# A change to a kernel

A Trainium2 kernel in raw Bass for eight cores. Each change is traced through the code before it is run; then its result is given, and at the end why.

## The inputs

The reference program's inputs, by name, type and shape, before any split over the cores:

~~~text
L0_attn_x: float32 [4, 4096, 1024]
L0_attn_qW: float32 [4, 256, 256]
L0_attn_qb: float32 [4, 256]
L0_attn_kW: float32 [4, 256, 256]
L0_attn_kb: float32 [4, 256]
L0_attn_vW: float32 [4, 256, 256]
L0_attn_vb: float32 [4, 256]
L0_attn_oW: float32 [4, 256, 256]
L0_attn_ob: float32 [4, 256]
L0_attn_J: float32 [1024]
L0_ffn_weight: float32 [1024, 1024]
L0_ffn_bias: float32 [1024]
L1_attn_Wq: float32 [1024, 1024]
L1_attn_bq: float32 [1024]
L1_attn_Wk: float32 [1024, 128]
L1_attn_bk: float32 [128]
L1_attn_Wv: float32 [1024, 128]
L1_attn_bv: float32 [128]
L1_attn_Wo: float32 [1024, 1024]
L1_attn_bo: float32 [1024]
L1_ffn_W_r: float32 [1024, 1024]
L1_ffn_W_k: float32 [1024, 1024]
L1_ffn_W_v: float32 [1024, 1024]
L1_ffn_mu_r: float32 [1024]
L1_ffn_mu_k: float32 [1024]
~~~

## The kernel

This version passes the check below. Parts that the changes do not touch are left out, as marked.

~~~python
import numpy as np
import ml_dtypes
import contextlib
import concourse.bass as bass
import concourse.mybir as mybir
from concourse.bass_utils import run_bass_kernel_spmd
F32 = mybir.dt.float32
BF16 = mybir.dt.bfloat16
F32R = mybir.dt.float32r
I32 = mybir.dt.int32
AF = mybir.ActivationFunctionType
ALU = mybir.AluOpType
AX = mybir.AxisListType
MAGIC = float(np.float32(1.5 * 2 ** 23))
D = 1024
SEQ = 4096
SPAN = 2176
NSL = SPAN // 128
QUAT_TAB = {
    (0, 0): (0, 1), (0, 1): (1, -1), (0, 2): (2, -1), (0, 3): (3, -1),
    (1, 0): (1, 1), (1, 1): (0, 1), (1, 2): (3, -1), (1, 3): (2, 1),
    (2, 0): (2, 1), (2, 1): (3, 1), (2, 2): (0, 1), (2, 3): (1, -1),
    (3, 0): (3, 1), (3, 1): (2, -1), (3, 2): (1, 1), (3, 3): (0, 1),
}
BIAS_SGN = np.array([[1, -1, -1, -1], [1, 1, 1, -1], [1, -1, 1, 1], [1, 1, -1, 1]],
                    np.float32)
TILES = [(2048, 128), (0, 512), (512, 512), (1024, 512), (1536, 512)]
NT = len(TILES)
STEPS = [(T, c, hh, s) for T, (a, w) in enumerate(TILES) for c in range(8) for hh in (0, 1)
         for s in range(16 * w // 512)]
NST = len(STEPS)
SPP = [32 * w // 512 for a, w in TILES]
BASE = [sum(8 * SPP[t] for t in range(T)) for T in range(NT + 1)]
HSP = [16 * w // 512 for a, w in TILES]
HEADS = [(T, c, hh) for T in range(NT) for c in range(8) for hh in (0, 1)]
HBASE = [BASE[T] + (2 * c + hh) * HSP[T] for T, c, hh in HEADS]
RING = 6
VS = 66 * 16
def q_tile(i):
    return (i + 1) % NT
def a_units():
    out = []
    for i in range(8):
        out += [("k", i, 0), ("k", i, 1), ("v", i, 0), ("v", i, 1)]
        if i < NT:
            out += [("q", i, 0), ("q", i, 1)]
    return out
def b_plan():
    plan = {e: {} for e in ("pe", "dve", "act", "pool", "sp")}
    def put(e, it, *what):
        plan[e].setdefault(it, []).append(what)
    def phase(T, p):
        return BASE[T] + 16 * p
    def half(at, name, T, j, nh):
        ic = 0
        for p, n in ((1, 1), (2, 1), (3, 1), (4, 1), (5, 2), (6, 2)):
            put("pe", at + 5 + 2 * p, name, T, j, nh, ic, ic + n)
            ic += n
        put("dve", at + 18, "z1" if name == "o" else "z2", T, j, nh)
    def first(T, R, j, p):
        put("pool", phase(R, p) + 1, "xb", T, j)
        for nh in range(2):
            half(phase(R, p + nh), "o", T, j, nh)
        put("dve", phase(R, p + 1) + 18.5, "st1", T, j)
        put("act", phase(R, p + 2) + 6, "r1", T, j)
        put("dve", phase(R, p + 2) + 9, "n1", T, j)
    def quantised(T, j, a, b):
        put("dve", a, "qa", T, j)
        put("dve", b, "qb", T, j)
        put("sp", b + 4, "t", T, j)
        if T != "w":
            put("pool", b + 6, "xf", T, j)
    def second(T, R, j, p, st, r, n, y):
        for nh in range(2):
            half(phase(R, p + nh), "f", T, j, nh)
        put("dve", st, "st2", T, j)
        put("act", r, "r2", T, j)
        put("dve", n, "n2", T, j)
        put("sp", y, "y2", T, j)
    for k in range(8):
        a = (20, 44)[k] if k < 2 else phase(1, k - 2) + 5
        quantised("w", k, a, a + 0.5)
        put("sp", a - 60 if k > 3 else 0, "fw", k)
    put("sp", phase(1, 6), "fwst")
    for nh in range(2):
        put("sp", phase(1, 6) + 1 + nh, "wld", 0, "o", nh)
        put("sp", phase(1, 8 + nh) + 19, "wld", 0, "f", nh)
        put("sp", phase(1, 12 + nh) + 19, "wld", 1, "o", nh)
    put("sp", phase(1, 3), "xld", 0, 0)
    first(0, 1, 0, 8)
    quantised(0, 0, phase(1, 10) + 10, phase(1, 11) + 6)
    second(0, 1, 0, 12, phase(1, 13) + 18.5, phase(1, 14) + 6, phase(1, 14) + 9, phase(1, 14) + 12)
    for j in range(4):
        put("sp", phase(1, 14) + 13 if j == 0 else phase(1, 8) + j, "xld", 1, j)
    for R in range(2, NT):
        T = R - 1
        for j in range(4):
            first(T, R, j, 2 * j)
            quantised(T, j, phase(R, 2 * j + 5) + 6, phase(R, 2 * j + 6) + 6)
            at = phase(R, 10 + 2 * j)
            end = R == NT - 1 and j == 3
            second(T, R, j, 8 + 2 * j, phase(R, 9 + 2 * j) + 18.5, *((at + 3, at + 5, at + 6) if end else
                                                                      (at + 6, at + 9, at + 12)))
            put("sp", at + (7 if end else 16), "xld", R, j)
        for nh in range(2):
            put("sp", phase(R, 6 + nh) + 19, "wld", T, "f", nh)
            put("sp", phase(R, 14 + nh) + 19, "wld", R, "o", nh)
    L = NT - 1
    B = BASE[L]
    put("pool", B + 100, "w1qkv")
    put("sp", B + 220, "x2", 4)
    for i in range(2):
        put("sp", B + 230, "x2", i)
    E = NST + 8
    put("sp", E, "wld", L, "f")
    put("sp", E + 1, "x2", 2)
    put("pool", E + 1, "wk")
    put("pool", E + 24, "w1o")
    put("pool", E + 75, "wr")
    def prep(i, at):
        for n, e in enumerate(at):
            put("pe", e, "pre", *i, n)
            put("dve" if n == 1 else "act", e + 0.5, "prev", *i, n)
    def last(j, o, z1, n1, q, z2, n2):
        put("pool", NST - 8 + 2 * j, "xb", L, j)
        for i in range(8):
            put("pe", o + 0.1 * i, "o", L, j, i // 4, 2 * (i % 4), 2 * (i % 4) + 2)
        for nh in range(2):
            put("dve", z1 + 0.1 * nh, "z1", L, j, nh)
        put("dve", z1 + 0.2, "st1", L, j)
        put("act", z1 + 2.6, "r1", L, j)
        put("dve", n1, "n1", L, j)
        put("dve", q, "qa", L, j)
        put("dve", q + 0.1, "qb", L, j)
        put("pool", q + 8, "xf", L, j)
        put("pe", q + 8.6, "t", L, j)
        put("act", q + 9.2, "tev", L, j)
        for i in range(8):
            put("pe", q + 10.4 + 0.1 * i, "f", L, j, i // 4, 2 * (i % 4), 2 * (i % 4) + 2)
        for nh in range(2):
            put("dve", z2 + 0.1 * nh, "z2", L, j, nh)
        put("dve", z2 + 0.2, "st2", L, j)
        put("act", z2 + 3, "r2", L, j)
        put("dve", n2, "n2", L, j)
        put("sp", n2, "y2", L, j)
    last(0, E + 5, E + 8.6, E + 15.2, E + 24.2, E + 42.4, E + 54)
    last(1, E + 9, E + 12.2, E + 19.2, E + 33.8, E + 55, E + 66.6)
    last(2, E + 14, E + 16.2, E + 23.2, E + 45.4, E + 67.6, E + 70.6)
    last(3, E + 18, E + 20.2, E + 32.8, E + 58, E + 71.6, E + 76)
    prep((4, -1), [E + 0.5 * n for n in range(10)])
    prep((0, -1), [E + e for e in (13.5, 17.5, 21.7, 23.5, 25.3, 27, 28.8, 30.6, 32.4, 38)])
    prep((1, -1), [E + 40 + 2.1 * n for n in range(10)])
    prep((2, -1), [E + 62.1 + 1.8 * n for n in range(10)])
    for j in range(4):
        e = E + 80 + 5 * j
        put("pe", e, "yt", L, j)
        put("act", e + 0.4, "yte", L, j)
        prep((3, j), [e + 0.5 + 0.45 * n for n in range(10)])
    whole = {"pe": NST + 8, "dve": NST + 13, "act": NST, "pool": 0, "sp": NST + 8}
    for e in plan:
        seq = {}
# ... lines 162 to 165 left out
PAIR_AT = {"s": 0.0, "mx": 0.4, "ex": 1.38, "tp": 2.22, "pt": 2.93}
HALF_AT = {"pv": (10.29, 10.12), "na": (11.35, 10.59), "o": (13.86, 14.07), "z3": (14.17, 14.65),
           "r": (20.53, 19.33), "sga": (20.92, 21.67), "k": (22.42, 22.64), "relu": (23.77, 23.78),
           "sq": (24.72, 26.66), "v": (25.96, 24.89), "u": (25.64, 24.58)}
CHUNK_AT = {"resl": 4.9, "res": 6.08, "at": 11.44, "ate": 12.72, "st3": 14.91, "r3": 15.7, "n3": 15.16,
            "xt": 15.24, "xte": 16.27, "mix": 21.45, "sg1": 22.91, "sg2": 25.29, "z4": 29.48, "st4": 32.47,
            "r4": 34.6, "n4": 38.02, "st": 33.83}
ENGINE = {"pe": ("s", "tp", "pv", "at", "o", "xt", "r", "k", "v"),
          "dve": ("mx", "na", "z3", "st3", "n3", "u", "st4", "n4"),
          "act": ("ex", "ate", "r3", "xte", "sga", "sg1", "sg2", "relu", "r4"),
          "pool": ("resl", "res", "mix", "sq", "z4"), "sp": ("st",)}
def c_plan():
    plan = {}
    for e, names in ENGINE.items():
        seq = []
        for t in range(NSL):
            for name in names:
# ... lines 183 to 186 left out
                else:
                    seq.append((8 * t + CHUNK_AT[name], name, t))
            seq += [(8 * t + p + PAIR_AT["pt"], "pt", t, p) for p in range(8) if e == ("act" if p % 2 else "dve")]
        plan[e] = [w[1:] for w in sorted(seq)]
    return plan
class Counts:
    def __init__(self, nc, stack, known):
        self.nc, self.stack, self.known = nc, stack, known
        self.handles, self.n, self.value = {}, {}, {}
    def handle(self, sem):
        if sem not in self.handles:
            self.handles[sem] = self.stack.enter_context(self.nc.semaphore("S_" + sem))
            self.n[sem] = 0
        return self.handles[sem]
    def up(self, sem, *key, by=1):
        h = self.handle(sem)
        self.n[sem] += by
        self.value[(sem,) + key] = self.n[sem]
        return h, by
    def at(self, sem, *key):
        if self.known and (sem,) + key not in self.known:
            raise KeyError((sem,) + key)
        return self.handle(sem), self.known.get((sem,) + key, 1)
def build_program(known):
    nc = bass.Bass("TRN2", target_bir_lowering=False, dynamic_dma_scratch_size=8192)
    def din(name, shape, dt=F32):
        return nc.dram_tensor(name, shape, dt, kind="ExternalInput").ap()
    XF = din("XF", [D, SEQ])
    XST = din("XST", [SPAN, D])
    QW = din("QW", [4, 256, 256]); QB4 = din("QB4", [128, 8])
    KW = din("KW", [4, 256, 256]); KB4 = din("KB4", [128, 8])
    KWS = din("KWS", [4, 256, 256]); KB4S = din("KB4S", [128, 8])
    VW = din("VW", [4, 256, 256]); VBI = din("VBI", [1, D])
    OW = din("OW", [4, 256, 256]); OBI = din("OBI", [1, D])
    JV = din("JV", [128, 8])
    FW = din("FW", [D, D]); FB = din("FB", [1, D])
# ... lines 223 to 226 left out
    WRT = din("WRT", [D, D]); WKT = din("WKT", [D, D]); WVT = din("WVT", [D, D])
    MUR = din("MUR", [128, 8]); MUK = din("MUK", [128, 8])
    BANDM = din("BANDM", [128, 384], BF16)
    IDENT = din("IDENT", [128, 128])
    QD = nc.dram_tensor("QD", [8, 128, SPAN], BF16, kind="Internal").ap()
    WOD = nc.dram_tensor("WOD", [128, 8 * D], BF16, kind="Internal").ap()
    FWD = nc.dram_tensor("FWD", [128, 8 * D], BF16, kind="Internal").ap()
    OBD = nc.dram_tensor("OBD", [1, D], F32, kind="Internal").ap()
    SUMD = nc.dram_tensor("SUMD", [16 * NT, 512], F32, kind="Internal").ap()
    Y2SP = nc.dram_tensor("Y2SP", [SPAN, D], BF16, kind="Internal").ap()
    YOUT = nc.dram_tensor("YOUT", [SPAN, D], F32, kind="ExternalOutput").ap()
    stack = contextlib.ExitStack()
    with (
        nc.sbuf_tensor("TY2", [128, 20000], F32) as TY2t,
        nc.sbuf_tensor("TY3", [128, 19456], F32) as TY3t,
        nc.sbuf_tensor("TE", [128, 20480], BF16) as TEt,
        nc.sbuf_tensor("TX", [128, 5120], F32) as TXt,
        nc.sbuf_tensor("BIASB", [128, 64], F32) as BIASB_t,
        nc.sbuf_tensor("SMALL", [128, 192], F32) as SMALL_t,
        nc.sbuf_tensor("IDB", [128, 128], BF16) as IDB_t,
        nc.psum_tensor("PALL", [128, 4096], F32) as PALL_t,
        stack,
        nc.Block() as block,
    ):
        C = Counts(nc, stack, known)
        up, at = C.up, C.at
        TY2 = TY2t.ap(); TY3 = TY3t.ap(); TE = TEt.ap(); TX = TXt.ap()
        BIASB = BIASB_t.ap(); SMALL = SMALL_t.ap(); PALL = PALL_t.ap(); IDB = IDB_t.ap()
        def bview(t, byte_off, cols):
            return t.bitcast(BF16)[:, byte_off // 2:byte_off // 2 + cols]
        def fview(t, byte_off, cols):
            return t.bitcast(F32)[:, byte_off // 4:byte_off // 4 + cols]
        def PB(b, a, n, dt=None):
            if dt is not None:
                return PALL.bitcast(dt)[:, 1024 * b + a: 1024 * b + a + n]
            return PALL[:, 512 * b + a: 512 * b + a + n]
        def KB(c, a, n, p0=0, np_=128):
            return TY3.bitcast(BF16)[p0:p0 + np_, c * SEQ + a:c * SEQ + a + n]
        VALL = bview(TY2, 0, 32 * VS + 64)
        def VB(sub, a):
            return VALL[:, sub * VS:sub * VS + VS].rearrange("p (h d) -> p h d", d=66)[:, a // 64:a // 64 + 8, 0:64]
        def ONES(sub):
            return VALL[:, sub * VS:sub * VS + VS].rearrange("p (h d) -> p h d", d=66)[:, :, 64:66]
        def VONE(sub, h):
            return VALL[:, sub * VS + 66 * h:sub * VS + 66 * h + 128]
        def KTB(sgn, w, ih, half):
            a = (0 if sgn > 0 else 2048) + (w * 2 + ih) * 256 + half * 128
            return bview(TE, 24576, 4096)[:, a:a + 128]
        def QTB(sgn, w, ih, half):
            a = (0 if sgn > 0 else 2048) + (w * 2 + ih) * 256 + half * 128
            return bview(TE, 32768, 4096)[:, a:a + 128]
        VWB = bview(TE, 0, 8 * D)
        VPOS = bview(TY2, 61440, 2048)
        OPOS = bview(TY2, 57344, 2048)
        def OSTG(comp):
            return bview(TY2, 40960 + comp * 4096, 2048)
        VBST = fview(TY2, 36864, 1024)
        OBST = fview(TY2, 32768, 1024)
        OBROW = fview(TY2, 28672, 1024)
        def XA(p, c, a, n):
            if p == 0:
                return bview(TE, 16384, 4096)[:, c * 512 + a:c * 512 + a + n]
            return bview(TY3, 65536, 4096)[:, c * 512 + a:c * 512 + a + n]
        def SQ(h, j, n):
            return TX[:, h * 2048 + j * 512:h * 2048 + j * 512 + n]
        VBB = TX[:, 4096:5120]
        ONEF = TX[:, 0:128]
        def QS(h, j, n):
            return bview(TY2, 67712 + h * 4096, 2048)[:, j * 512:j * 512 + n]
        WB = bview(TE, 0, 8 * D)
        def EXPS(m):
            return bview(TE, 16384, RING * 1024)[:, (m % RING) * 1024:(m % RING + 1) * 1024]
        OBB = fview(TE, 28672, 1024)
        def QB(g, w, p0=0, np_=128):
            return TE[p0:p0 + np_, 16384 + g % 4 * 512:16384 + g % 4 * 512 + w]
        def Z(j):
            return TX[:, (j % 4) * 1024:(j % 4 + 1) * 1024]
        FBB = TX[:, 4096:5120]
        def ATT(T, c):
            k = (8 * T + c - 8) % 12 * 512 if T else 4096 + 128 * c
            return bview(TY3, 65536, 6144)[:, k:k + TILES[T][1]]
        SHIFT = BIASB[:, 59:60]
        TQ = fview(TY2, 67712, 512)
        MQ = fview(TY2, 69760, 512)
        XD = bview(TY2, 71808, 1024)
        def NUM1(T, c):
            return fview(TY2, 75904 + (0 if T else c % 4 * 512), TILES[T][1])
        def DEN1(T, c):
            return fview(TY2, 77952 + (0 if T else c % 4 * 512), TILES[T][1])
        def XDT(T, j):
            return bview(TE, 38912, 1024) if T < NT - 1 and j % 2 else bview(TY2, 73856, 1024)
        def Y2O(T, j):
            return bview(TE, 36864, 1024) if T < NT - 1 else bview(TY2, 51200 + 2048 * j, 1024)
        def TEV(T):
            return "teva" if T == NT - 1 else "tdm"
        def read(T):
            return "tmm" if T == NT - 1 else "tdm"
        def PBANK(T, nh):
            return 4 + nh if T == NT - 1 else 7 - nh
        def HEND(T, c, hh):
            return BASE[T] + (2 * c + hh + 1) * HSP[T] - 1
        FWB = bview(TY2, 34816, 8 * D)
        def WFF(T):
            return WB if T < NT - 1 else FWB
# ... lines 331 to 333 left out
        XLAST = bview(TY3, 20480, D)
        B1VB = fview(TY3, 22528, 128)
        def X2(i, ic, a, n):
            t = bview(TY3, 24576 + 8192 * i, 4096) if i < 4 else XLAST
            w = 512 if i < 4 else 128
            return t[:, ic * w + a:ic * w + a + n]
        def K1(a, n, p0=0, np_=128):
            return TY3.bitcast(BF16)[p0:p0 + np_, 28672 + a:28672 + a + n]
        def V1(kc, n=1):
            return bview(TE, 32768 + kc * 256, n * 128)
        def Q1(c, a, n, p0=0, np_=128):
            return TY2.bitcast(BF16)[p0:p0 + np_, c * SPAN + a:c * SPAN + a + n]
        W1OB = bview(TE, 0, 8 * D)
        WRB = bview(TY2, 34816, 8 * D)
        WKB = bview(TE, 16384, 8 * D)
        WVB = bview(TY3, 0, 8 * D)
        def PT(t, p):
            return bview(TY2, 51200 + ((8 * t + p) % 9) * 1536, 768)
        def PX(t, p):
            return bview(TY3, 24576 + (p % 4) * 1536, 768)
        def Z3(t):
            return fview(TY3, 30720 + (t % 2) * 4096, D)
        def X3(t):
            return bview(TY3, 38912 + (t % 4) * 2048, D)
        def Z4(t):
            return fview(TY3, 47104 + (t % 2) * 4096, D)
# ... lines 360 to 362 left out
        def X3T(t):
            return bview(TY3, 65536 + (t % 2) * 2064, 1032).rearrange("p (c x) -> p c x", x=129)
        XR = bview(TY3, 69664, D)
        BAND = bview(TY3, 71712, 384)
        def EDGES(hh):
            return bview(TY3, 71712 + 128 * hh, 512).rearrange("p (x c) -> p x c", c=256)[64 * hh:64 * hh + 64, :, 0:64]
        MU = fview(TY3, 72480, 16)
        def DEN(t, a, n):
            return SMALL[:, (t % 2) * 16 + a:(t % 2) * 16 + a + n]
        def NEGM(t, a, n):
            return SMALL[:, 32 + (t % 2) * 16 + a:32 + (t % 2) * 16 + a + n]
        UNITS = a_units()
        NU = len(UNITS)
        UIDX = {u: i for i, u in enumerate(UNITS)}
        BP = b_plan()
        PREP = [(i, -1, oc) for i in (4, 0, 1, 2) for oc in range(10)]
# ... lines 379 to 381 left out
        def part_of(i, j):
            return (0, TILES[q_tile(i)][1]) if j < 0 else (128 * j, 128)
        def readout(w):
            return ("yte",) + w[:2] if w[2] == "yt" else ("prevv" if w[2] == 1 else "prev",) + w
        CP = c_plan()
        tbank = {w: n % 2 for n, w in enumerate(w for w in CP["pe"] if w[0] in ("tp", "at", "xt"))}
        LASTB = (NT - 1, TILES[-1][1] // 128 - 1)
        def prev_chunk(T, j):
            if T == "w":
                return ("w", j - 1) if j else None
            if j:
                return (T, j - 1)
            return (T - 1, TILES[T - 1][1] // 128 - 1) if T else ("w", 7)
        @block.sync
        def _(y):
            y.dma_start(out=SMALL[:, 0:8], in_=JV).then_inc(*up("jload", by=16))
            y.dma_start(out=SMALL[:, 8:16], in_=KB4).then_inc(*up("kb4", by=16))
            y.dma_start(out=SMALL[:, 48:56], in_=KB4S).then_inc(*up("kb4s", by=16))
            y.dma_start(out=VBST, in_=VBI.broadcast_to([128, D])).then_inc(*up("vbst", by=16))
            y.dma_start(out=SMALL[:, 16:24], in_=QB4).then_inc(*up("qb4", by=16))
            y.dma_start(out=OBST, in_=OBI.broadcast_to([128, D])).then_inc(*up("obst", by=16))
            for comp in range(4):
# ... lines 404 to 414 left out
            def q_load(g):
                T, c, hh = HEADS[g]
                a, w = TILES[T]
                for p in (0, 64):
                    y.dma_start(out=QB(g, w, p, 64), in_=QD[c, 64 * hh:64 * hh + 64, a:a + w]
                                ).then_inc(*up("ql%d" % (g % 4), g, by=16))
# ... lines 421 to 431 left out
            def beside(it):
                for name, *k in BP["sp"].get(it, ()):
                    if name == "fw":
                        if k[0] >= 4:
                            y.wait_ge(*at("quant", "w", k[0] - 4))
                        y.dma_start(out=Z(k[0]), in_=FW[128 * k[0]:128 * k[0] + 128, :]
                                    ).then_inc(*up("zl%d" % (k[0] % 4), "w", k[0], by=16))
                    elif name == "t":
                        T, j = k
                        y.wait_ge(*at("quant", T, j))
                        if T == "w":
                            dst = WB.rearrange("p (c o) -> p c o", o=D)[:, :, 128 * j:128 * j + 128]
                        else:
                            dst = XDT(T, j).rearrange("p (c o) -> p c o", o=128)
                            if j >= 2 or T >= 2:
                                y.wait_ge(*at("fmm", *((T, j - 2) if j >= 2 else (T - 1, j + 2)), 1))
                            elif T == 1 and j == 0:
                                y.wait_ge(*at("fmm", 0, 0, 1))
                        y.dma_start_transpose(dst, XD).then_inc(*up("tdm", T, j, by=16))
                    elif name == "fwst":
                        y.wait_ge(*at("tdm", "w", 7))
                        y.dma_start(out=FWD, in_=WB).then_inc(*up("fwst", by=16))
                    elif name == "wld":
                        T, which, *nh = k
                        y.wait_ge(*at("fwst"))
                        wide = [f.rearrange("p (c n) -> p c n", n=D) for f in (WFF(T), WOD, FWD)]
                        if which == "o":
                            cols = slice(512 * nh[0], 512 * nh[0] + 512)
                            y.wait_ge(*at("wost"))
                            if T:
                                y.wait_ge(*at("fmm", T - 1, TILES[T - 1][1] // 128 - 1, nh[0]))
                            y.dma_start(out=WB.rearrange("p (c n) -> p c n", n=D)[:, :, cols], in_=wide[1][:, :, cols]
                                        ).then_inc(*up("wld%d" % nh[0], T, which, by=16))
                        else:
                            y.wait_ge(*(at("omm", T, TILES[T][1] // 128 - 1, nh[0]) if T < NT - 1 else at("pv", NST - 1)))
                            for n in nh or (0, 1):
                                cols = slice(512 * n, 512 * n + 512)
                                y.dma_start(out=wide[0][:, :, cols], in_=wide[2][:, :, cols]
                                            ).then_inc(*up("wld%d" % n, T, which, by=16))
                    elif name == "xld":
                        T, j = k
                        if T > 1 or T == 1 and j == 0:
                            y.wait_ge(*at("y2sp", T - 1, j))
                        else:
                            y.wait_ge(*at("quant", "w", 4 + j))
                        r0 = TILES[T][0] + 128 * j
                        y.dma_start(out=Z(j), in_=XST[r0:r0 + 128, :]).then_inc(*up("zl%d" % j, T, j, by=16))
                    elif name == "y2":
                        T, j = k
                        r0 = TILES[T][0] + 128 * j
                        y.wait_ge(*at("n2", T, j))
                        y.dma_start(out=Y2SP[r0:r0 + 128, :], in_=Y2O(T, j)).then_inc(*up("y2sp", T, j, by=16))
                    elif name == "x2":
                        i, = k
                        a, w = TILES[q_tile(i)]
                        y.wait_ge(*at("y2sp", q_tile(i), w // 128 - 1))
                        y.wait_ge(*at("sc", BASE[4] + (4 + i if i < 4 else 3) * SPP[4] - 1))
                        y.dma_start_transpose((bview(TY3, 24576 + 8192 * i, 4096) if i < 4 else XLAST
                                               ).rearrange("p (c n) -> p c n", n=w), Y2SP[a:a + w, :]
                                              ).then_inc(*up("x2_%d" % i, by=16))
# ... lines 492 to 527 left out
        def _(g):
            def table(dst, W_ap, sem):
                g.dma_start(out=dst.rearrange("p (w h c) -> p w h c", h=2, c=256),
                            in_=W_ap.rearrange("w (h p) c -> p w h c", p=128)).then_inc(*up(sem, by=16))
            def x_load(i):
                src = XF[:, 512 * i:512 * i + 512].rearrange("(c p) n -> p c n", p=128)
                dst = (bview(TE, 16384, 4096) if i % 2 == 0 else bview(TY3, 65536, 4096)
                       ).rearrange("p (c n) -> p c n", n=512)
                if i >= 2:
                    kind = ("q" if i - 2 < NT else "v", i - 2, 1)
                    g.wait_ge(*at("amm", UIDX[kind], 3))
                for c in range(0, 8, 4):
                    g.dma_start(out=dst[:, c:c + 4, :], in_=src[:, c:c + 4, :]).then_inc(*up("x%d" % (i % 2), i, by=16))
# ... lines 541 to 548 left out
            for w in range(4):
                for ob in range(4):
                    d_, s_ = OBROW[0:1, ob * 256:(ob + 1) * 256], OBST[0:1, w * 256:(w + 1) * 256]
                    sgn = float(BIAS_SGN[ob, w])
                    if w == 0:
                        op = g.tensor_scalar(d_, s_, sgn, None, ALU.mult)
                    else:
                        if ob == 0:
                            g.wait_ge(*at("obw", w - 1))
                        op = g.tensor_tensor(d_, d_, s_, ALU.add if sgn > 0 else ALU.subtract)
                op.then_inc(*(up("obw", w) if w < 3 else up("obrow")))
            for i in range(2, 8):
                if i == 5:
                    g.wait_ge(*at("amm", UIDX[("k", 3, 1)], 3))
                    table(bview(TE, 24576, 2048), KWS, "kpos2")
                x_load(i)
            def weight(dst, W_ap, sem):
                g.dma_start(out=dst.rearrange("p (c n) -> p c n", c=8), in_=W_ap.rearrange("(c p) n -> p c n", p=128)
                            ).then_inc(*up(sem, by=16))
            def beside(it):
                for name, *k in BP["pool"].get(it, ()):
                    if name == "xb":
                        T, j = k
                        g.wait_ge(*at("obb"))
                        g.wait_ge(*at("zl%d" % j, T, j))
                        g.tensor_tensor(Z(j), Z(j), OBB, ALU.add).then_inc(*up("xb", T, j))
                    elif name == "xf":
                        T, j = k
                        g.wait_ge(*at("fbb"))
                        g.wait_ge(*at("quant", T, j))
                        g.tensor_tensor(Z(j), Z(j), FBB, ALU.add).then_inc(*up("xf", T, j))
                    elif name == "w1qkv":
                        g.wait_ge(*at("sc", BASE[4] + 2 * SPP[4] - 1))
                        weight(W1QB, W1Q, "w1q")
                        g.wait_ge(*at("sc", BASE[4] + 3 * SPP[4] - 1))
                        weight(W1KB, W1K, "w1k")
                        weight(W1VB, W1V, "w1v")
                        g.dma_start(out=B1VB, in_=B1V.broadcast_to([128, 128])).then_inc(*up("b1v", by=16))
                    elif name == "w1o":
                        g.wait_ge(*at("omm", NT - 1, 3, 1))
                        weight(W1OB, W1O, "w1o")
                    elif name == "wk":
                        g.wait_ge(*at("pv", NST - 1))
                        g.wait_ge(*at("xb", NT - 1, 3))
                        weight(WKB, WKT, "wk")
                    else:
                        g.wait_ge(*at("fmm", NT - 1, 3, 1))
                        weight(WRB, WRT, "wr")
            for it in BP["pool"]:
                beside(it)
            g.wait_ge(*at("y2sp", *LASTB))
            g.wait_ge(*at("pre", *PREP[-1]))
            weight(WVB, WVT, "wv")
            g.memset(X3T(1)[:, :, 128:129], 0.0).then_inc(*up("x3zero"))
            for name, t, *k in CP["pool"]:
                if name == "resl":
                    if t >= 2:
# ... lines 606 to 609 left out
                elif name == "res":
                    g.wait_ge(*at("b1o"))
                    g.wait_ge(*at("resl%d" % (t % 2), t))
                    g.tensor_tensor(Z3(t), Z3(t), B1BB, ALU.add).then_inc(*up("res", t))
                elif name == "mix":
                    new, old = X3T(t)[:, :, 1:129], X3T(t)[:, :, 0:128]
# ... lines 616 to 625 left out
                    for i, (dst, name_) in enumerate(((XR, "rmm"), (XK, "kmm"))):
# ... lines 627 to 633 left out
                        g.wait_ge(*at("mixm", t, i))
                        g.tensor_tensor(dst.rearrange("p (c x) -> p c x", x=128), m3, old, ALU.add
                                        ).then_inc(*up("mix", t, i))
                elif name == "sq":
# ... lines 638 to 644 left out
                else:
                    g.wait_ge(*at("u", t, 0))
                    g.wait_ge(*at("u", t, 1))
                    g.tensor_tensor(Z4(t), Z4(t), X3(t), ALU.add).then_inc(*up("z4", t))
        @block.scalar
        def _(s):
            s.wait_ge(*at("jred"))
            s.activation(SMALL[:, 32:40], SMALL[:, 24:32], AF.Sin, accum_out=SMALL[:, 40:41]).then_inc(*up("sin"))
            for u, (kind, i, h) in enumerate(UNITS):
                if kind == "v":
                    continue
                n = 512 if kind == "k" else TILES[q_tile(i)][1]
                col = 0 if kind == "q" else 8 if i < 4 else 42
                for j in range(4):
                    oc = h + 2 * j
                    s.wait_ge(*at("amm", u, j))
                    if j == 0:
                        s.wait_ge(*at("bias"))
                        if u >= 2:
                            before = [w for w in range(u) if UNITS[w][0] != "v" and UNITS[w][2] == h][-1]
                            s.wait_ge(*at("aev", before, 3))
                    s.activation(SQ(h, j, n), PB(4 * (u % 2) + j, 0, n), AF.Square,
                                 bias=BIASB[:, col + oc:col + oc + 1]).then_inc(*up("sq", u, j))
                s.wait_ge(*at("ssum", u))
                s.activation(SQ(h, 0, n), SQ(h, 0, n), AF.Ln, bias=BIASB[:, 62:63]).then_inc(*up("sqln", u))
                s.wait_ge(*at("sqln", u))
                s.activation(SQ(h, 0, n), SQ(h, 0, n), AF.Exp, scale=-0.5).then_inc(*up("rn", u))
            def rstd_b(name, T, j):
                base = 96 + 16 * j if name == "r1" else 160
                var = SMALL[:, base + 13:base + 14]
                s.wait_ge(*at(name + "v", T, j))
                s.activation(var, var, AF.Ln, bias=BIASB[:, 61:62]).then_inc(*up(name + "ln", T, j))
                s.wait_ge(*at(name + "ln", T, j))
                s.activation(var, var, AF.Exp, scale=-0.5).then_inc(*up(name, T, j))
            def beside(it):
                for name, T, j, *k in BP["act"].get(it, ()):
                    if name in ("r1", "r2"):
                        rstd_b(name, T, j)
                        continue
                    if name == "tev":
                        s.wait_ge(*at("tmm", T, j))
                        s.wait_ge(*at("fmm", *prev_chunk(T, j), 1))
                        s.activation(XDT(T, j), PB(4, 0, 1024, BF16), AF.Copy).then_inc(*up("teva", T, j))
                        continue
                    if name == "yte":
                        s.wait_ge(*at("yt", T, j))
                        s.activation(bview(TY3, 24576 + 8192 * 3, 4096).rearrange("p (c n) -> p c n", n=512)
                                     [:, :, 128 * j:128 * j + 128],
                                     PB(pbank[(T, j, "yt")], 0, 1024, BF16).rearrange("p (c n) -> p c n", n=128),
                                     AF.Copy).then_inc(*up("yte", T, j))
                        continue
                    oc, = k
                    x, w = part_of(T, j)
                    a = TILES[q_tile(T)][0] + x
                    s.wait_ge(*at("pre", T, j, oc))
                    s.wait_ge(*at("b1"))
                    if oc == 0:
                        dst, col = K1(128 + a, w), 40
                    else:
                        dst, col = Q1(oc - 2, a, w), 30 + oc
                        if (T, j, oc) == PREP[2]:
                            s.wait_ge(*at("hd", NT - 1, 7, 1))
                    s.activation(dst, PB(pbank[(T, j, oc)], 0, w), AF.Identity, bias=BIASB[:, col:col + 1]
                                 ).then_inc(*up("prev", T, j, oc))
            s.wait_ge(*at("cv"))
            s.activation(BIASB[:, 59:60], BIASB[:, 63:64], AF.Exp).then_inc(*up("shift"))
            for m in range(NST):
                beside(m)
                s.wait_ge(*at("sc", m))
                if m >= RING:
                    s.wait_ge(*at("pv", (m - RING) | 1))
                s.activation(EXPS(m), PB(2 * (m % 3), 0, 1024), AF.Exp, scale=0.125).then_inc(*up("exp", m))
            for it in BP["act"]:
                if it >= NST:
                    beside(it)
            s.wait_ge(*at("y2sp", *LASTB))
            for name, t, *k in CP["act"]:
                if name == "ex":
                    p, = k
                    s.wait_ge(*at("mx", t, p))
                    for hh in (0, 1):
                        c = 2 * p + hh
                        if hh == 0 and 8 * t + p >= 4:
                            s.wait_ge(*at("tp", t if p > 3 else t - 1, (p - 4) % 8))
                        op = s.activation(PX(t, p)[:, hh * 384:hh * 384 + 384], PB(2 * (p % 2) + hh, 0, 384), AF.Exp,
                                          bias=NEGM(t, c, 1), scale=1.0, accum_out=DEN(t, 8 * hh + p, 1))
                    op.then_inc(*up("ex", t, p))
# ... lines 732 to 751 left out
                elif name == "sga":
                    nh, = k
                    s.wait_ge(*at("rmm", t, nh))
                    if t:
                        s.wait_ge(*at("sg2", t - 1))
                    s.activation(EX[:, 512 * nh:512 * nh + 512], PB(6 + nh, 0, 512), AF.Exp, scale=-1.0
                                 ).then_inc(*up("sga", t, nh))
                elif name == "sg1":
                    s.wait_ge(*at("sga", t, 0))
                    s.wait_ge(*at("sga", t, 1))
                    s.activation(EX, EX, AF.Ln, bias=BIASB[:, 60:61]).then_inc(*up("sg1", t))
                elif name == "sg2":
                    s.wait_ge(*at("sg1", t))
                    if t:
                        s.wait_ge(*at("u", t - 1, 0))
                        s.wait_ge(*at("u", t - 1, 1))
                    s.activation(SG, EX, AF.Exp, scale=-1.0).then_inc(*up("sg2", t))
                elif name == "relu":
                    nh, = k
# ... lines 771 to 774 left out
                else:
                    col = 141 if name == "r3" else 157
                    var = SMALL[:, col:col + 1]
                    s.wait_ge(*at(name + "v", t))
                    s.activation(var, var, AF.Ln, bias=BIASB[:, 61:62]).then_inc(*up(name + "ln", t))
                    s.wait_ge(*at(name + "ln", t))
                    s.activation(var, var, AF.Exp, scale=-0.5).then_inc(*up(name, t))
        @block.vector
        def _(v):
            def chain(op):
                op.then_inc(*up("dv", C.n.get("dv", 0)))
                v.wait_ge(C.handle("dv"), C.n["dv"])
            v.memset(BIASB[:, 62:63], 1e-6)
            v.memset(BIASB[:, 61:62], 1e-5)
            v.memset(BIASB[:, 60:61], 1.0)
            v.memset(ONEF, 1.0).then_inc(*up("vset"))
            v.wait_ge(*at("jload"))
            chain(v.tensor_scalar(SMALL[:, 24:32], SMALL[:, 0:8], float(1 / (2 * np.pi)), MAGIC, ALU.mult, ALU.add))
            chain(v.tensor_scalar(SMALL[:, 24:32], SMALL[:, 24:32], MAGIC, None, ALU.subtract))
            v.scalar_tensor_tensor(SMALL[:, 24:32], SMALL[:, 24:32], float(-2 * np.pi), SMALL[:, 0:8], ALU.mult, ALU.add
                                   ).then_inc(*up("jred"))
            v.wait_ge(*at("kpos"))
            v.tensor_scalar(bview(TE, 28672, 2048), bview(TE, 24576, 2048), -1.0, None, ALU.mult).then_inc(*up("kneg", 0))
            def bias_cols(col, src):
                for w in range(4):
                    for ob in range(4):
                        d_ = BIASB[:, col + 2 * ob:col + 2 * ob + 2]
                        s_ = SMALL[:, src + 2 * w:src + 2 * w + 2]
                        sgn = float(BIAS_SGN[ob, w])
                        if w == 0:
                            op = v.tensor_scalar(d_, s_, sgn, None, ALU.mult)
                        else:
                            op = v.tensor_tensor(d_, d_, s_, ALU.add if sgn > 0 else ALU.subtract)
                    if w < 3:
                        chain(op)
# ... lines 810 to 814 left out
            v.wait_ge(*at("qb4"))
            bias_cols(0, 16).then_inc(*up("bias"))
            v.wait_ge(*at("vbst"))
            for w in range(4):
                for ob in range(4):
                    d_, s_ = VBB[:, ob * 256:(ob + 1) * 256], VBST[:, w * 256:(w + 1) * 256]
                    sgn = float(BIAS_SGN[ob, w])
                    if w == 0:
                        op = v.tensor_scalar(d_, s_, sgn, None, ALU.mult)
                    else:
                        op = v.tensor_tensor(d_, d_, s_, ALU.add if sgn > 0 else ALU.subtract)
                chain(op)
            v.wait_ge(*at("csum"))
            v.tensor_scalar(BIASB[:, 63:64], PB(4, 0, 1), 0.1 / 1024.0, None, ALU.mult).then_inc(*up("cv"))
            def big_weight(dst, pos, comp):
                for ob in range(4):
                    w_idx, sgn = QUAT_TAB[(ob, comp)]
                    op = v.tensor_scalar(dst.rearrange("p (h c) -> p h c", c=D)[:, :, ob * 256:(ob + 1) * 256],
                                         pos[:, w_idx * 512:(w_idx + 1) * 512].rearrange("p (h c) -> p h c", c=256),
                                         float(sgn), None, ALU.mult)
                return op
            v.wait_ge(*at("vpos"))
            for comp in range(4):
                big_weight(VWB[:, comp * 2048:(comp + 1) * 2048], VPOS, comp).then_inc(*up("vwb", comp))
            v.wait_ge(*at("qpos"))
            v.tensor_scalar(bview(TE, 36864, 2048), bview(TE, 32768, 2048), -1.0, None, ALU.mult).then_inc(*up("qneg"))
            for u, (kind, i, h) in enumerate(UNITS):
                if kind == "v":
# ... lines 843 to 870 left out
                v.wait_ge(*at("sq", u, 1))
                v.tensor_tensor(SQ(h, 0, n), SQ(h, 0, n), SQ(h, 1, n), ALU.add).then_inc(*up("s01", u))
                v.wait_ge(*at("sq", u, 3))
                v.tensor_tensor(SQ(h, 2, n), SQ(h, 2, n), SQ(h, 3, n), ALU.add).then_inc(*up("s23", u))
                v.wait_ge(*at("s01", u))
                v.wait_ge(*at("s23", u))
                v.tensor_tensor(SQ(h, 0, n), SQ(h, 0, n), SQ(h, 2, n), ALU.add).then_inc(*up("ssum", u))
                v.wait_ge(*at("rn", u))
                if kind == "q" and i:
                    v.wait_ge(*at("qst%d" % h, i - 1))
                for j in range(4):
                    oc = h + 2 * j
                    dst = KB(oc, 512 * i, n) if kind == "k" else QS(h, j, n)
                    v.scalar_tensor_tensor(dst, PB(4 * (u % 2) + j, 0, n), BIASB[:, col + oc:col + oc + 1], SQ(h, 0, n),
                                           ALU.add, ALU.mult).then_inc(*up("aev", u, j))
            def quant(T, j, nh):
                z = Z(j)
# ... lines 888 to 915 left out
            def add_half(name, T, j, nh, mm, base_ready):
                zh = Z(j)[:, nh * 512:nh * 512 + 512]
                v.wait_ge(*at(*base_ready))
                v.wait_ge(*at(mm, T, j, nh))
                v.tensor_tensor(zh, PB(PBANK(T, nh), 0, 512), zh, ALU.add).then_inc(*up(name, T, j, nh))
            def stats(name, T, j, base, done):
                for nh in range(2):
                    v.wait_ge(*at(name, T, j, nh))
                    op = v.bn_stats(SMALL[:, base + 6 * nh:base + 6 * nh + 6], Z(j)[:, nh * 512:nh * 512 + 512])
                chain(op)
                v.bn_aggr(SMALL[:, base + 12:base + 14], SMALL[:, base:base + 12]).then_inc(*up(done, T, j))
            def beside(it):
                for name, T, j, *k in BP["dve"].get(it, ()):
                    if name in ("qa", "qb"):
                        quant(T, j, 0 if name == "qa" else 1)
                    elif name == "z1":
                        add_half("z1", T, j, k[0], "omm", ("xb", T, j))
                    elif name == "st1":
                        stats("z1", T, j, 96 + 16 * j, "r1v")
                    elif name == "n1":
                        v.wait_ge(*at("r1", T, j))
                        v.tensor_scalar(Z(j), Z(j), SMALL[:, 108 + 16 * j:109 + 16 * j],
                                        SMALL[:, 109 + 16 * j:110 + 16 * j], ALU.subtract, ALU.mult
                                        ).then_inc(*up("n1", T, j))
                    elif name == "z2":
                        add_half("z2", T, j, k[0], "fmm", ("xf", T, j))
                    elif name == "st2":
                        stats("z2", T, j, 160, "r2v")
                    elif name == "prev":
                        x, w = part_of(T, j)
                        if (T, j, 1) == PREP[1]:
                            v.wait_ge(*at("sc", NST - 1))
                            v.wait_ge(*at("y2sp", NT - 2, 3))
                            v.memset(K1(0, 128), 0.0)
                            v.memset(K1(128 + SPAN, 128), 0.0)
                            v.memset(V1(0), 0.0)
                            v.memset(V1(1 + NSL), 0.0).then_inc(*up("pads"))
                            v.wait_ge(*at("b1v"))
                        v.wait_ge(*at("pre", T, j, 1))
                        v.tensor_tensor(V1(1 + 4 * T + x // 128, w // 128).rearrange("p (c d) -> p c d", d=128),
                                        PB(pbank[(T, j, 1)], 0, w).rearrange("p (c d) -> p c d", d=128),
                                        B1VB.unsqueeze(1).broadcast_to([128, w // 128, 128]), ALU.add
                                        ).then_inc(*up("prevv", T, j, 1))
                    elif name == "n2":
                        v.wait_ge(*at("r2", T, j))
                        if T < NT - 1 and prev_chunk(T, j)[0] != "w":
                            v.wait_ge(*at("y2sp", *prev_chunk(T, j)))
                        v.tensor_scalar(Y2O(T, j), Z(j), SMALL[:, 172:173], SMALL[:, 173:174], ALU.subtract, ALU.mult
                                        ).then_inc(*up("n2", T, j))
            def head_out(T, c, hh):
                w = TILES[T][1]
                lo = 64 * hh
                v.wait_ge(*at("shift"))
                v.wait_ge(*at("pv", HEND(T, c, hh)))
                v.tensor_scalar(DEN1(T, c)[lo:lo + 1, :], PB(6 + hh, 0, w)[64:65, :], SHIFT[64:65, :], None, ALU.mult
                                ).then_inc(*up("den", T, c, hh))
                v.tensor_scalar(NUM1(T, c)[lo:lo + 64, :], PB(6 + hh, 0, w)[0:64, :], SHIFT[0:64, :], None, ALU.mult
                                ).then_inc(*up("hd", T, c, hh))
            def pair_out(T, c):
# ... lines 975 to 978 left out
                DN = DEN1(T, c)
# ... lines 980 to 999 left out
            NA_FIRST = 0 if HALF_AT["na"][0] < HALF_AT["na"][1] else 1
            for name, t, *k in CP["dve"]:
# ... lines 1002 to 1028 left out
                elif name == "z3":
# ... lines 1030 to 1032 left out
                    v.wait_ge(*at("omm1", t, nh))
                    v.tensor_tensor(zh, PB(6 + nh, 0, 512), zh, ALU.add).then_inc(*up("z3", t, nh))
                elif name in ("st3", "st4"):
                    z, base = (Z3(t), 128) if name == "st3" else (Z4(t), 144)
# ... lines 1037 to 1069 left out
        def _(t):
            t.wait_ge(*at("sin"))
            t.wait_ge(*at("vset"))
            t.matmul(PB(4, 0, 1), ONEF, SMALL[:, 40:41], start=True, stop=True).then_inc(*up("csum"))
            for u, (kind, i, h) in enumerate(UNITS):
                n = TILES[q_tile(i)][1] if kind == "q" else 512
# ... lines 1076 to 1102 left out
            def free(b):
                if bank[b]:
                    t.wait_ge(*at(*bank[b]))
# ... lines 1106 to 1138 left out
            def product(name, T, j, nh, ics, lhs, weight, done):
                b = PBANK(T, nh)
                if ics[0] == 0:
                    free(b)
                for ic in range(*ics):
                    op = t.matmul(PB(b, 0, 512), lhs(ic), weight[:, ic * D + nh * 512:ic * D + nh * 512 + 512],
                                  start=(ic == 0), stop=(ic == 7))
                if ics[1] == 8:
                    op.then_inc(*up(name, T, j, nh))
                    bank[b] = (done, T, j, nh)
            def beside(it):
                for name, T, j, *part in BP["pe"].get(it, ()):
                    if name == "o":
                        nh, *ics = part
                        if ics[0] == 0:
                            t.wait_ge(*at("wld%d" % nh, T, "o"))
                            t.wait_ge(*at("att", T, 7))
                        product("omm", T, j, nh, ics, lambda ic: ATT(T, ic)[:, 128 * j:128 * j + 128], WB, "z1")
                    elif name == "t":
                        t.wait_ge(*at("quant", T, j))
                        t.wait_ge(*at("idb"))
                        free(4)
                        for c in range(8):
                            op = t.transpose(PB(4, c * 128, 128, BF16), XD[:, c * 128:c * 128 + 128], IDB)
                        op.then_inc(*up("tmm", T, j))
                        bank[4] = (TEV(T), T, j)
                    elif name == "yt":
                        n = PREP.index((T, j, "yt"))
                        t.wait_ge(*at("n2", T, j))
                        t.wait_ge(*at(*readout(PREP[n - 4])))
                        for c in range(8):
                            op = t.transpose(PB(pbank[PREP[n]], c * 128, 128, BF16), Y2O(T, j)[:, c * 128:c * 128 + 128],
                                             IDB)
                        op.then_inc(*up("yt", T, j))
                    elif name == "pre":
                        oc, = part
                        n = PREP.index((T, j, oc))
                        if oc == 0:
                            t.wait_ge(*(at("x2_%d" % T) if j < 0 else at("yte", NT - 1, j)))
                        if n < 3:
                            t.wait_ge(*at(("w1k", "w1v", "w1q")[oc]))
                        if n >= 4:
                            t.wait_ge(*at(*readout(PREP[n - 4])))
                        elif n == 0:
                            t.wait_ge(*at("exp", NST - 1))
                        a, w = part_of(T, j)
                        dst = PB(pbank[PREP[n]], 0, w)
                        for x in range(0, w, 128 if oc == 1 else w):
                            for ic in range(8):
                                if oc == 1:
                                    op = t.matmul(dst[:, x:x + 128], X2(T, ic, a + x, 128),
                                                  W1VB[:, 128 * ic:128 * ic + 128], start=(ic == 0), stop=(ic == 7))
                                else:
                                    lhsT = (W1KB[:, 128 * ic:128 * ic + 128] if oc == 0 else
                                            W1QB[:, D * ic + 128 * (oc - 2):D * ic + 128 * (oc - 1)])
                                    op = t.matmul(dst, lhsT, X2(T, ic, a, w), start=(ic == 0), stop=(ic == 7))
                        op.then_inc(*up("pre", T, j, oc))
                    else:
                        nh, *ics = part
                        if ics[0] == 0:
                            t.wait_ge(*at("wld%d" % nh, T, "f"))
                            t.wait_ge(*at(TEV(T), T, j))
                        product("fmm", T, j, nh, ics, lambda ic: XDT(T, j)[:, 128 * ic:128 * ic + 128], WFF(T), "z2")
# ... lines 1202 to 1220 left out
            def square(name, t_, nh, lhs, weight, done):
                free(6 + nh)
                for ic in range(8):
                    op = t.matmul(PB(6 + nh, 0, 512), lhs[:, 128 * ic:128 * ic + 128],
                                  weight[:, ic * D + nh * 512:ic * D + nh * 512 + 512], start=(ic == 0), stop=(ic == 7))
                op.then_inc(*up(name, t_, nh))
                bank[6 + nh] = done
# ... lines 1228 to 1314 left out
def build():
    return build_program(build_program({})[1])[0]
# ... lines 1317 to 1364 left out
def out_slice(core):
    return (0, 0, SEQ - SPAN + 129) if core % 2 == 0 else (129, SEQ - SPAN + 129, SPAN - 129)
def kernel(**inputs):
    nc = build()
    in_maps = [make_inputs(c, inputs) for c in range(8)]
    res = run_bass_kernel_spmd(nc, in_maps, core_ids=list(range(8)))
    out = np.empty((4, SEQ, D), np.float32)
    for c in range(8):
        l0, g0, n = out_slice(c)
        out[c // 2, g0:g0 + n] = res.results[c]["YOUT"][l0:l0 + n]
    return out
~~~

## The check

Each version is built for the chip and then run in the instruction-level simulator with its race detector on. The run must end, and the outputs must be finite and agree with the reference within bounds. A version can fail by a data race, a semaphore race, a deadlock, NaN or inf, wrong values, a read of memory that it has not written, or a refusal by the build. The simulator fills memory that was never written with NaN and refuses most reads of bytes that still belong to an earlier tile.

## Change 1, to the kernel above

~~~diff
--- before.py
+++ after.py
@@ -62,7 +62,7 @@
         for nh in range(2):
             half(phase(R, p + nh), "o", T, j, nh)
         put("dve", phase(R, p + 1) + 18.5, "st1", T, j)
-        put("act", phase(R, p + 2) + 6, "r1", T, j)
+        put("pool", phase(R, p + 2) + 6, "r1", T, j)
         put("dve", phase(R, p + 2) + 9, "n1", T, j)
     def quantised(T, j, a, b):
         put("dve", a, "qa", T, j)
@@ -74,7 +74,7 @@
         for nh in range(2):
             half(phase(R, p + nh), "f", T, j, nh)
         put("dve", st, "st2", T, j)
-        put("act", r, "r2", T, j)
+        put("pool", r, "r2", T, j)
         put("dve", n, "n2", T, j)
         put("sp", y, "y2", T, j)
     for k in range(8):
@@ -128,7 +128,7 @@
         for nh in range(2):
             put("dve", z1 + 0.1 * nh, "z1", L, j, nh)
         put("dve", z1 + 0.2, "st1", L, j)
-        put("act", z1 + 2.6, "r1", L, j)
+        put("pool", z1 + 2.6, "r1", L, j)
         put("dve", n1, "n1", L, j)
         put("dve", q, "qa", L, j)
         put("dve", q + 0.1, "qb", L, j)
@@ -140,7 +140,7 @@
         for nh in range(2):
             put("dve", z2 + 0.1 * nh, "z2", L, j, nh)
         put("dve", z2 + 0.2, "st2", L, j)
-        put("act", z2 + 3, "r2", L, j)
+        put("pool", z2 + 3, "r2", L, j)
         put("dve", n2, "n2", L, j)
         put("sp", n2, "y2", L, j)
     last(0, E + 5, E + 8.6, E + 15.2, E + 24.2, E + 42.4, E + 54)
@@ -567,7 +567,15 @@
                             ).then_inc(*up(sem, by=16))
             def beside(it):
                 for name, *k in BP["pool"].get(it, ()):
-                    if name == "xb":
+                    if name in ("r1", "r2"):
+                        T, j = k
+                        base = 96 + 16 * j if name == "r1" else 160
+                        var = SMALL[:, base + 13:base + 14]
+                        g.wait_ge(*at(name + "v", T, j))
+                        g.tensor_scalar(var, var, 1e-5, None, ALU.add).then_inc(*up(name + "e", T, j))
+                        g.wait_ge(*at(name + "e", T, j))
+                        g.tensor_tensor(var, var, BIASB[:, 58:59], ALU.pow).then_inc(*up(name, T, j))
+                    elif name == "xb":
                         T, j = k
                         g.wait_ge(*at("obb"))
                         g.wait_ge(*at("zl%d" % j, T, j))
@@ -669,18 +677,8 @@
                 s.activation(SQ(h, 0, n), SQ(h, 0, n), AF.Ln, bias=BIASB[:, 62:63]).then_inc(*up("sqln", u))
                 s.wait_ge(*at("sqln", u))
                 s.activation(SQ(h, 0, n), SQ(h, 0, n), AF.Exp, scale=-0.5).then_inc(*up("rn", u))
-            def rstd_b(name, T, j):
-                base = 96 + 16 * j if name == "r1" else 160
-                var = SMALL[:, base + 13:base + 14]
-                s.wait_ge(*at(name + "v", T, j))
-                s.activation(var, var, AF.Ln, bias=BIASB[:, 61:62]).then_inc(*up(name + "ln", T, j))
-                s.wait_ge(*at(name + "ln", T, j))
-                s.activation(var, var, AF.Exp, scale=-0.5).then_inc(*up(name, T, j))
             def beside(it):
                 for name, T, j, *k in BP["act"].get(it, ()):
-                    if name in ("r1", "r2"):
-                        rstd_b(name, T, j)
-                        continue
                     if name == "tev":
                         s.wait_ge(*at("tmm", T, j))
                         s.wait_ge(*at("fmm", *prev_chunk(T, j), 1))
@@ -787,6 +785,7 @@
             v.memset(BIASB[:, 62:63], 1e-6)
             v.memset(BIASB[:, 61:62], 1e-5)
             v.memset(BIASB[:, 60:61], 1.0)
+            v.memset(BIASB[:, 58:59], -0.5)
             v.memset(ONEF, 1.0).then_inc(*up("vset"))
             v.wait_ge(*at("jload"))
             chain(v.tensor_scalar(SMALL[:, 24:32], SMALL[:, 0:8], float(1 / (2 * np.pi)), MAGIC, ALU.mult, ALU.add))
~~~

### Trace

1. The hunks in order.
 - `first`: the "r1" entry moves from the act plan to the pool plan, same time `phase(R, p + 2) + 6`.
 - `second`: "r2" moves from act to pool, same time `r`.
 - `last`: "r1" at `z1 + 2.6` moves to pool.
 - `last`: "r2" at `z2 + 3` moves to pool.
 - Pool `beside`: a new branch takes r1/r2, reads and writes `var` (SMALL column base+13), waits r1v/r2v, raises a new semaphore r1e/r2e and then r1/r2, and reads BIASB column 58.
 - Scalar: `rstd_b` and its dispatch are removed, with its r1ln/r2ln semaphores.
 - Vector: one memset of BIASB[:, 58:59] to -0.5.

2. Operands. The columns are SMALL 109 + 16j for r1 and 173 for r2, both SBUF, so GpSimd meets no PSUM. The arithmetic is (var + 1e-5)^-0.5, which equals the removed exp(-0.5 ln(var + 1e-5)), BIASB column 61 being 1e-5. Whether the pow op is accepted on this engine, the Trainium skill does not say. The two Pool instructions touch the same partitions per core, and the wait on `name + "e"` stands between them anyway.

3. Who writes BIASB column 58 first? `v.memset(BIASB[:, 58:59], -0.5)` stands before the ONEF memset that raises vset, at the head of the vector queue. The printed views use columns 59 to 63 as constants, and the bias columns start at 0, 8, 30, 40 and 42. A bias block of 8 from 42 ends at 49, so 58 is not covered by these. Pool reads it after r1v, raised by a much later vector instruction with many waited `chain` steps between. The ScalarE queue is strict FIFO per the Trainium skill's PSUM page, and so is VectorE's. This read is supplied.

4. Removed waits. `rstd_b` held a wait on r1v/r2v and on r1ln/r2ln. The first is repeated in the pool branch. The second is replaced by r1e/r2e. Vector's `v.wait_ge(*at("r1", T, j))` and `at("r2", T, j)` still find their names, raised once per (T, j) from the pool block, so the second build pass finds the keys.

5. The issuing queue matters next. ScalarE ran r1/r2 between the exps. Pool runs `for it in BP["pool"]: beside(it)` in one stream, with blocking waits, so each new entry is placed among xb, xf and the weight loads. The lines that finish `plan` are left out. Is the order ascending in time? In insertion order "wk" (E + 1), put before the `last` calls, would come ahead of `xb(L, 3)`, yet "wk" holds `g.wait_ge(*at("xb", NT - 1, 3))`; the passing code would then stop on itself. So the pool plan must be walked in time order, at least for these entries.

6. Numbers. Widths 128, 512, 512, 512, 512 give SPP = 8, 32, 32, 32, 32 and BASE = 0, 64, 320, 576, 832, 1088. So NST = 1088, L = 4, B = 832, E = 1096.

7. First trip: T = 0, R = 1. xb(0,0) is at phase(1,8)+1 = 193, r1(0,0) at phase(1,10)+6 = 230, vector n1 at 233. xf is at phase(1,11)+6+6 = 252, r2 at phase(1,14)+6 = 294, n2 at 297. xld(1,0) is on SP at 301 and xb(1,0) at phase(2,0)+1 = 321. Pool reaches r2(0,0) before xb(1,0), which needs its result through y2sp(0,0). That closes for this tile.

8. Middle trip: T = 2, R = 3 with BASE[3] = 576. r2(2,3) is at phase(3,16)+6 = 838; n2 841, y2 844, xld(3,3) at 848. The dependent xb(3,3) is at phase(4,6)+1 = 929, well after 838. xb(3,0) at 833 lies before 838, but needs only zl0 for (3,0), hence y2sp(2,0) and r2(2,0) at phase(3,10)+6 = 742. No inversion.

9. Last boundary: T = 3, R = 4, j = 3, where `end` is true. Here `at = phase(4, 16)` = 832 + 256 = 1088, so the triple is r2 at 1091, n2 at 1093, y2 at 1094, and xld(4,3) at `at + 7` = 1095. For the last tile, `put("pool", NST - 8 + 2 * j, "xb", L, j)` gives xb(4,0..3) at 1080, 1082, 1084, 1086. So Pool meets xb(4,3) at 1086 before r2(3,3) at 1091. Does xb(4,3) need r2(3,3)?

10. Following the waits.
 - Pool xb(4,3): `g.wait_ge(*at("zl%d" % j, T, j))`, that is zl3 at the value given to (4,3). Its increments are w3, w7, (1,3), (2,3), (3,3), (4,3), so 96, and only the sixth load reaches it.
 - That load is SP's xld(4,3): `if T > 1 ...: y.wait_ge(*at("y2sp", T - 1, j))`, that is y2sp(3,3).
 - y2(3,3) on SP: `y.wait_ge(*at("n2", T, j))`.
 - n2(3,3) on vector: `v.wait_ge(*at("r2", T, j))`.
 - r2(3,3) is now raised only by the pool branch, at 1091, behind xb(4,3) in the same stream.
 The cycle is closed. Before the change ScalarE raised r2(3,3), so Pool could sit at xb(4,3) meanwhile.

11. Can another path release it? zl3 is raised only by SP loads into Z(3), and no later one exists. The rounding hinted by `whole` cannot help, since whole["pool"] is 0 and 1086 against 1091 differ by five. No schedule matters, because each link is a fixed wait.

12. Remaining pool order in the tail, after "wk" at E + 1. r1(4,j) at E + 11.2, 14.8, 18.8, 22.8; w1o at E + 24; xf at E + 32.2, 41.8, 53.4, 66; r2 at E + 45.4, 58, 70.6, 74.6; wr at E + 75. w1o waits omm(4,3,1), issued at E + 18.7 on PE, and each r2 follows the xf its own z2 needs. These hold no cycle of their own, and are never reached.

13. Weighing. Arithmetic, column 58 and semaphore keys are sound on the printed lines; pow's acceptance stays open. The stop at xb(4,3) is certain on any schedule: Pool, SP and vector wait on each other, so the forecast is a hang near step 1086.

Verdict before the run: it deadlocks (chance of passing: 3 in 100).

### Result

The version deadlocked.

~~~text
DeadlockException: Deadlock detected!
simulate(): machine quiescent with 5 timeline(s) still parked — deadlock:
  Core 0: PL waits for SP, SP waits for DVE, DVE waits for PL.
  Core 0: PL is stuck at I-1146 (EventSemaphore, just before kernel.py:582): S_zl3 (Sem123) is 80 and must be >= 96. SP I-844 (DMACopy, kernel.py:478) would add 16, but comes 5 instructions after I-839, where SP is stuck.
  Core 0: SP is stuck at I-839 (EventSemaphore, just before kernel.py:483): S_n2 (Sem143) is 12 and must be >= 13. DVE I-9365 (TensorScalarPtr, kernel.py:962) would add 1, but comes 2 instructions after I-9363, where DVE is stuck; 4 more instructions would add to it.
  Core 0: DVE is stuck at I-9363 (EventSemaphore, just before kernel.py:962): S_r2 (Sem173) is 12 and must be >= 13. PL I-1151 (TensorTensor, kernel.py:577) would add 1, but comes 5 instructions after I-1146, where PL is stuck; 4 more instructions would add to it.
  Core 0: ACT is stuck at I-5432 (EventSemaphore, just before kernel.py:705): S_pre (Sem181) is 5 and must be >= 6. PE I-19951 (Matmult, kernel.py:1193) would add 1, but comes 8 instructions after I-19943, where PE is stuck; 74 more instructions would add to it.
  Core 0: PE is stuck at I-19943 (EventSemaphore, just before kernel.py:1193): S_prevv (Sem247) is 0 and must be >= 1. DVE I-9374 (TensorTensor, kernel.py:954) would add 1, but comes 11 instructions after I-9363, where DVE is stuck; 7 more instructions would add to it.
~~~

## Trying a fix

Steps 9 and 10 found it: Pool parks in `xb` with S_zl3 at 80 of 96, SP on S_n2 and DVE on S_r2, both 12 of 13. The last tile's xb(4,3) must be planned after r2(3,3) at 1091 and before "wk" at 1097.

~~~diff
--- before.py
+++ after.py
@@ -123,5 +123,5 @@
             put("dve" if n == 1 else "act", e + 0.5, "prev", *i, n)
     def last(j, o, z1, n1, q, z2, n2):
-        put("pool", NST - 8 + 2 * j, "xb", L, j)
+        put("pool", NST + 2 * j, "xb", L, j)
         for i in range(8):
             put("pe", o + 0.1 * i, "o", L, j, i // 4, 2 * (i % 4), 2 * (i % 4) + 2)
~~~

The last xb entries move to 1088, 1090, 1092 and 1094, so r2(3,3) at 1091 precedes xb(4,3), and all precede "wk" at 1097 and z1 from 1104.6. The other Pool entries of r1, r2 and xf follow their vector producers in planned time. A left-out use of BIASB column 58, or accuracy of pow in the later stages, could still fail. Twelve r2 rounds already ran, which makes a pass likely. Chance of passing: 88 in 100.

The patched version passed the check.

The pass confirms that Pool now clears r2(3,3) before xb(4,3), and the change is kept whole; the patched version was not run on a chip. The patch cures the stop but adds more order than needed: xb(4,2), now at 1092, also falls behind r2(3,3) at 1091, though it does not need it. By the same planned times, moving the j = 3 entry alone would do. The try's order of 1091 before 1094 rests on the left-out lines that finish `plan`.

## Why change 1 failed

The rule that decides comes from the code and the message: a blocking wait holds everything behind it on its engine, even work that it needs by way of other engines. In the first kernel the same xb and load stood unchanged, but ScalarE raised r2, so Pool could wait without blocking it. The waits are real semaphore waits, so a chip would hang too (not run).

The trace in hindsight. The forecast was right. Steps 9 and 10 decided it, and they hold. Step 3 is false where it has bias columns that "start at 0, 8, 30, 40 and 42": `30 + oc` with oc from 2 gives 32 to 39. Column 58 is still not covered by these. Step 5 is false for the tail where it says that ScalarE ran r1/r2 "between the exps": the entries from `NST` on, r2(3,3) at 1091 among them, ran after the last exp, in the loop `if it >= NST`. Step 5's time order and step 11's reading of `whole` rest on the left-out lines after `seq = {}`; the message bears out the order, with Pool stuck at xb's wait ahead of r2. The pass of the patched version settles for the simulator the open doubt whether `ALU.pow` is accepted on Pool, and that the rest of the change gives good values; on a chip this is not run. No second fault showed.

To carry over. When work moves to another in-order engine, list that engine's entries by position. For each wait placed ahead of the moved entry, follow the producers back through the other engines to see whether they need the moved result, above all at the last tile, where the spacing differs. Follow the moved entry's own waits in the same way against the entries that now stand behind it.
